# A change to a kernel

A Trainium2 kernel in raw Bass. Each change is traced through the code before it is run; then its result is given, and at the end why.

## The inputs

From the reference program:

~~~python
kernel_name = 'mk_flamingo_gated_d1_seqx_r4_6d3a7f'
~~~

The reference program's inputs, by name, type and shape:

~~~text
x: float32 [16, 128, 256]
ctx_1024: float32 [16, 128, 256]
g_xattn: float32 [1]
g_ffn: float32 [1]
L0_xattn_Wq: float32 [256, 256]
L0_xattn_Wk: float32 [256, 256]
L0_xattn_Wv: float32 [256, 256]
L0_xattn_Wo: float32 [256, 256]
L0_ffn_w1: float32 [1024, 256]
L0_ffn_conv_w: float32 [1024, 1, 3]
L0_ffn_conv_b: float32 [1024]
L0_ffn_w2: float32 [256, 1024]
~~~

## The kernel

This version passes the check below. Parts that the changes do not touch are left out, as marked.

~~~python
from contextlib import ExitStack
import concourse.bass as bass
from concourse import mybir
F32 = mybir.dt.float32
F32R = mybir.dt.float32r
BF16 = mybir.dt.bfloat16
ALU = mybir.AluOpType
ACT = mybir.ActivationFunctionType
AX = mybir.AxisListType
P = 128
NB = 16
D = 256
KD = D // P
NH = 16
DH = D // NH
HID = 1024
NC_ = HID // P
NG = 4
GH = NH // NG
ROW = P // NG
VW = DH + 1
AVW = P
PARTS = 3
SB = 4
GT = SB * P
NGRP = NB // SB
EPS_LN = 1e-5
EPS_Q = 1e-5
QMAX = 127.0
TILES = (3, 3, 2, 0)
ROUND = 12582912.0
def wait(eng, sem, value):
    if isinstance(value, int) and value <= 0:
        return
    eng.wait_ge(sem, value)
def apart(eng, passed):
    eng.sem_inc(passed, 1)
def build(nc, x, ctxT, wqT, wkT, wvT, woT, w1T, w2T, cwb, gates, out):
    with ExitStack() as stack:
        def sb(name, shape, dt=F32):
            return stack.enter_context(nc.sbuf_tensor(name, shape, dt))
        def ps(name, cols):
            return stack.enter_context(nc.psum_tensor(name, [P, cols], F32))
        def sem(name):
            return stack.enter_context(nc.semaphore(name))
        ident = sb("ident", [P, P])
        ident16 = sb("ident16", [P, P], BF16)
        ones = sb("ones", [P, P])
# ... lines 49 to 54 left out
        wq = sb("wq", [P, KD * D])
        wk = sb("wk", [P, KD * D])
        wv = sb("wv", [P, KD * D])
        wo = sb("wo", [P, KD * D])
        w1f = sb("w1f", [P, KD * HID])
        w2f = sb("w2f", [P, NC_ * D])
        w1q = sb("w1q", [P, KD * HID], BF16)
        w2q = sb("w2q", [P, NC_ * D], BF16)
        conv = sb("conv", [P, 4 * NC_])
        gate_row = sb("gate_row", [1, 2])
        gate = sb("gate", [P, 2])
        abs_sum = sb("abs_sum", [P, 2])
        w_mean = sb("w_mean", [P, 2])
        w_scale = sb("w_scale", [P, 2])
        w_deq = sb("w_deq", [P, 2])
# ... lines 70 to 78 left out
        QT = [sb(f"QT{i}", [P, KD * P]) for i in range(2)]
        KT = [sb(f"KT{i}", [P, KD * 2 * P]) for i in range(2)]
        QTr = sb("QTr", [P, KD * P], F32R)
        KTr = sb("KTr", [P, KD * 2 * P], F32R)
        V = [sb(f"V{i}", [P, (NH - 1) * VW + AVW]) for i in range(2)]
# ... lines 84 to 100 left out
        y = sb("y", [P, NGRP * NC_ * GT])
        z = [sb(f"z{i}", [P, HID]) for i in range(2)]
        zmax = [sb(f"zmax{i}", [P, 4]) for i in range(2)]
        zdeq = [sb(f"zdeq{i}", [P, 1]) for i in range(2)]
        zq = [sb(f"zq{i}", [P, HID]) for i in range(2)]
        zqT = [sb(f"zqT{i}", [P, HID], BF16) for i in range(2)]
        ps_max2 = ps("ps_max2", 1024)
# ... lines 108 to 110 left out
        ps_av = ps("ps_av", 512)
        ps_out = ps("ps_out", 512)
# ... lines 113 to 116 left out
        ps_xqT = ps_out[:, 0:PARTS * KD * P // 2].bitcast(BF16)
        ps_setup = ps_proj[:, 0:4]
        ps_z, ps_zq = ps_score, ps_proj
        ps_f = [ps_av[:, 0:D], ps_out[:, 0:D]]
        ps_zl = [ps_score, ps_max2]
        ident_zero, ident_done, ident16_done, const_done = (
            sem("ident_zero"), sem("ident_done"), sem("ident16_done"), sem("const_done"))
# ... lines 124 to 127 left out
        wk_in, wv_in, wq_in, wo_in = sem("wk_in"), sem("wv_in"), sem("wq_in"), sem("wo_in")
        small_in, gate_in, xres_in, w1_in, w2_in = (
            sem("small_in"), sem("gate_in"), sem("xres_in"), sem("w1_in"), sem("w2_in"))
        abs_done, sums_ready, gate_ready, gate_done = (
            sem("abs_done"), sem("sums_ready"), sem("gate_ready"), sem("gate_done"))
        mean_done, scale_done, deq_done, wq1_step, wq2_step = (
            sem("mean_done"), sem("scale_done"), sem("deq_done"), sem("wq1_step"), sem("wq2_step"))
        st1_done, mv1_done, var1_done, rstd1_done, xn_done = (
            sem("st1_done"), sem("mv1_done"), sem("var1_done"), sem("rstd1_done"), sem("xn_done"))
        xT_ready, xT_done, kv_ready, k_done, v_done, q_ready, q_done = (
            sem("xT_ready"), sem("xT_done"), sem("kv_ready"), sem("k_done"), sem("v_done"), sem("q_ready"), sem("q_done"))
        kr_done, qr_done, max_ready, max_done, neg_hi, neg_done, mT_ready, mT_done = (
            sem("kr_done"), sem("qr_done"), sem("max_ready"), sem("max_done"), sem("neg_hi"),
            sem("neg_done"), sem("mT_ready"), sem("mT_done"))
# ... lines 142 to 147 left out
        hi_done, rest_step, parts_done, xq_ready, xq_done = (
            sem("hi_done"), sem("rest_step"), sem("parts_done"), sem("xq_ready"), sem("xq_done"))
        h_ready, tap1_done, tap0_done, conv_done, z_done = (
            sem("h_ready"), sem("tap1_done"), sem("tap0_done"), sem("conv_done"), sem("z_done"))
        zT_ready, zmax_step, zs_done, zdeq_done, zq_done, zqT_ready, zqT_done, f_ready, res_done = (
            sem("zT_ready"), sem("zmax_step"), sem("zs_done"), sem("zdeq_done"), sem("zq_done"),
            sem("zqT_ready"), sem("zqT_done"), sem("f_ready"), sem("res_done"))
        w1q_done, w2q_done = sem("w1q_done"), sem("w2q_done")
        gp_passed, dve_passed, act_passed = sem("gp_passed"), sem("dve_passed"), sem("act_passed")
        stored, const_ones, mask_done, rest_mid = (
            sem("stored"), sem("const_ones"), sem("mask_done"), sem("rest_mid"))
# ... lines 159 to 162 left out
        def _(sp):
            def load_x(b, p):
                wait(sp, xn_done, b - 1)
                sp.dma_start(xin[p][:, :], x[bass.ds(b * P, P), :]).then_inc(x_in[p], 16)
            def load_c(b, p):
                wait(sp, kv_ready, b - 1)
                sp.dma_start(cin[p][:, :], ctxT[bass.ds(b * P, P), :]).then_inc(c_in[p], 16)
            load_x(0, 0)
            load_c(0, 0)
            tiled = "(k p) n -> p k n"
            sp.dma_start(wk[:, :].rearrange("p (k n) -> p k n", k=KD), wkT.rearrange(tiled, p=P)).then_inc(wk_in, 16)
            sp.dma_start(wv[:, :].rearrange("p (k n) -> p k n", k=KD), wvT.rearrange(tiled, p=P)).then_inc(wv_in, 16)
            sp.dma_start(wq[:, :].rearrange("p (k n) -> p k n", k=KD), wqT.rearrange(tiled, p=P)).then_inc(wq_in, 16)
            load_x(1, 1)
            load_c(1, 1)
            sp.dma_start(conv[:, :], cwb).then_inc(small_in, 16)
            sp.dma_start(gate_row[:, :], gates).then_inc(gate_in, 16)
            sp.dma_start(wo[:, :].rearrange("p (k n) -> p k n", k=KD), woT.rearrange(tiled, p=P)).then_inc(wo_in, 16)
            sp.dma_start(xres[:, :].rearrange("p (b n) -> p b n", b=NB),
                         x.rearrange("(b p) n -> p b n", p=P)).then_inc(xres_in, 16)
            sp.dma_start(w1f[:, :].rearrange("p (k n) -> p k n", k=KD), w1T.rearrange(tiled, p=P)).then_inc(w1_in, 16)
            sp.dma_start(w2f[:, :].rearrange("p (k n) -> p k n", k=NC_), w2T.rearrange(tiled, p=P)).then_inc(w2_in, 16)
            with sp.Fori(2, NB - 1, 2) as i:
                for p in range(2):
                    load_x(i + p, p)
                    load_c(i + p, p)
            with sp.Fori(0, NB) as v:
                sp.wait_ge(res_done, v + 1)
                sp.dma_start(out[bass.ds(v * P, P), :], xres[:, bass.ds(v * D, D)]).then_inc(stored, 16)
            sp.wait_ge(stored, 16 * NB)
        @block.gpsimd
        def _(gp):
            gp.memset(ident[:, :], 0.0).then_inc(ident_zero, 1)
            gp.memset(minus_half[:, :], -0.5).then_inc(const_done, 1)
            gp.memset(minus_round[:, :], -ROUND).then_inc(const_done, 1)
            gp.memset(plus_round[:, :], ROUND).then_inc(const_done, 1)
            gp.wait_ge(ident_zero, 1)
            gp.affine_select(out=ident[:, :], in_=ident[:, :], compare_op=ALU.not_equal, fill=1.0, base=0,
# ... lines 201 to 208 left out
            def inv_std1(b):
                inv_std(b, mv1, var1, rstd1, mv1_done, var1_done, rstd1_done)
            def inv_std2(b):
                inv_std(b, mv2, var2, rstd2, mv2_done, var2_done, rstd2_done)
# ... lines 213 to 220 left out
            def split(b):
                hi, mid, lo = (xpart[:, i * D:(i + 1) * D] for i in range(PARTS))
                gp.wait_ge(hi_done, b + 1)
                gp.tensor_tensor(xrest[:, :], xdq[:, :], hi, ALU.subtract).then_inc(rest_step, 1)
                gp.wait_ge(rest_step, b + 1)
                apart(gp, gp_passed)
                gp.tensor_copy(mid, xrest[:, :]).then_inc(rest_mid, 1)
                gp.wait_ge(rest_mid, b + 1)
                gp.tensor_tensor(lo, xrest[:, :], mid, ALU.subtract).then_inc(parts_done, 1)
            def step(b, p, a=True, ln=True, c=True, d=True):
                if ln:
                    inv_std1(b + 2)
                if a:
                    round_qk(b + 1, 1 - p)
                if d:
                    split(b - 2)
                if c:
                    inv_std2(b - 1)
            inv_std1(0)
            inv_std1(1)
            round_qk(0, 0)
            step(0, 0, c=False, d=False)
            step(1, 1, d=False)
            step(2, 0)
# ... lines 245 to 254 left out
        def _(pe):
            def x_transpose(b, p):
                pe.wait_ge(xn_done, b + 1)
                wait(pe, q_done, b)
                for t in range(KD):
                    mm = pe.transpose(ps_xT[:, t * P:(t + 1) * P], xn[p][:, t * P:(t + 1) * P], ident[:, :])
                mm.then_inc(xT_ready, 1)
            def project_k(b, p):
                pe.wait_ge(c_in[p], loads(b, p))
                wait(pe, v_done, b)
                for t in range(KD):
                    for k in range(KD):
                        pe.matmul(ps_k[:, t * P:(t + 1) * P], wk[:, k * D + t * P:k * D + (t + 1) * P],
                                  cin[p][:, k * P:(k + 1) * P], start=(k == 0), stop=(k == KD - 1))
            def project_v(b, p):
                for k in range(KD):
                    mm = pe.matmul(ps_v, cin[p][:, k * P:(k + 1) * P], wv[:, k * D:(k + 1) * D],
                                   start=(k == 0), stop=(k == KD - 1))
                mm.then_inc(kv_ready, 1)
            def project_q(b):
                pe.wait_ge(xT_done, b + 1)
                for t in range(KD):
                    for k in range(KD):
                        mm = pe.matmul(ps_q[:, t * P:(t + 1) * P], wq[:, k * D + t * P:k * D + (t + 1) * P],
                                       xnT[:, k * P:(k + 1) * P], start=(k == 0), stop=(k == KD - 1))
                mm.then_inc(q_ready, 1)
            def row_scores(b, g):
                pe.wait_ge(kr_done, b + 1)
                pe.wait_ge(qr_done, b + 1)
                wait(pe, max_done, NG * b + g - 1)
                rows = slice(g * ROW, (g + 1) * ROW)
                for t in range(KD):
                    mm = pe.matmul(ps_max[g % 2][:, t * 2 * P:(t + 1) * 2 * P], QTr[rows, t * P:(t + 1) * P],
                                   KTr[rows, t * 2 * P:(t + 1) * 2 * P], start=True, stop=True)
                mm.then_inc(max_ready, 1)
            def max_transpose(b):
                pe.wait_ge(neg_done, b + 1)
                wait(pe, exp_done, NG * b - 1)
                pe.transpose(ps_maxT, negmax[:, :], ident16[:, :]).then_inc(mT_ready, 1)
# ... lines 294 to 316 left out
            def att_transpose(b):
                pe.wait_ge(att_done, b + 1)
                wait(pe, xq_done, b - 1)
                for t in range(KD):
                    mm = pe.transpose(ps_aT[:, t * P:(t + 1) * P], att[:, t * P:(t + 1) * P], ident[:, :])
                mm.then_inc(aT_ready, 1)
            def project_out(b):
                pe.wait_ge(aT_done, b + 1)
                for t in range(KD):
                    mm = pe.matmul(ps_o, attT[:, t * P:(t + 1) * P], wo[:, t * D:(t + 1) * D],
                                   start=(t == 0), stop=(t == KD - 1))
                mm.then_inc(o_ready, 1)
            def part_transpose(b):
                pe.wait_ge(parts_done, b + 1)
                pe.wait_ge(x1_done, min(b + 2, NB) if isinstance(b, int) else b + 2)
                for i in range(PARTS * KD):
                    mm = pe.transpose(ps_xqT[:, i * P:(i + 1) * P], xpart[:, i * P:(i + 1) * P], ident16[:, :])
                mm.then_inc(xq_ready, 1)
            def step(b, p, a=True, c=True, d=True, extra=lambda k: None):
                n, np_ = b + 1, 1 - p
                if a:
                    x_transpose(n, np_)
                    project_k(n, np_)
                max_transpose(b)
                if a:
                    project_v(n, np_)
                    project_q(n)
                extra(0)
# ... lines 345 to 367 left out
                if a:
                    row_scores(n, 3)
            def hidden(G, c):
                wait(pe, conv_done, NC_ * G + c - 1)
                for i in range(PARTS):
                    for k in range(KD):
                        mm = pe.matmul(ps_max[c % 2], w1q[:, k * HID + c * P:k * HID + (c + 1) * P],
                                       xqT[:, bass.ds((i * KD + k) * NB * P + G * GT, GT)],
                                       start=(i == 0 and k == 0), stop=(i == PARTS - 1 and k == KD - 1))
                mm.then_inc(h_ready, 1)
            def first_tiles(k):
                if k == 0:
                    pe.wait_ge(w1q_done, 1)
                for c in (2 * k, 2 * k + 1):
                    hidden(0, c)
            pe.wait_ge(ident_done, 1)
            x_transpose(0, 0)
            pe.wait_ge(wk_in, 16)
            project_k(0, 0)
            pe.wait_ge(wv_in, 16)
            project_v(0, 0)
            pe.wait_ge(wq_in, 16)
            project_q(0)
            for g in range(NG):
                row_scores(0, g)
            pe.wait_ge(gate_in, 16)
            pe.wait_ge(const_ones, 1)
            pe.wait_ge(v_done, 1)
            pe.matmul(ps_setup[:, 0:2], ones[0:1, :], gate_row[:, :], start=True, stop=True).then_inc(gate_ready, 1)
            pe.wait_ge(ident16_done, 1)
            pe.wait_ge(pick_w_done, 1)
            pe.wait_ge(v_ones, 2)
            pe.wait_ge(gate_done, 1)
            step(0, 0, c=False, d=False)
            pe.wait_ge(wo_in, 16)
            step(1, 1, d=False)
            pe.wait_ge(abs_done, 1)
            pe.wait_ge(v_done, 3)
            pe.matmul(ps_setup[:, 2:4], ones[:, :], abs_sum[:, :], start=True, stop=True).then_inc(sums_ready, 1)
            pe.wait_ge(mean_done, 1)
            step(2, 0)
            step(3, 1)
            with pe.Fori(4, NB - 3, 2) as i:
                step(i, 0)
                step(i + 1, 1)
            step(NB - 2, 0)
            step(NB - 1, 1, a=False, extra=first_tiles)
            att_transpose(NB - 1)
            project_out(NB - 1)
            part_transpose(NB - 2)
            part_transpose(NB - 1)
            def z_transpose(G, j, bank):
                pe.wait_ge(z_done, SB * G + j + 1)
                for c in range(NC_):
                    mm = pe.transpose(bank[:, c * P:(c + 1) * P], z[j % 2][:, c * P:(c + 1) * P], ident[:, :])
                mm.then_inc(zT_ready, 1)
            def zq_transpose(G, j):
                pe.wait_ge(zq_done, SB * G + j + 1)
                for c in range(NC_):
                    mm = pe.transpose(ps_zq[:, c * P:(c + 1) * P], zq[j % 2][:, c * P:(c + 1) * P], ident[:, :])
                mm.then_inc(zqT_ready, 1)
            def project_down(G, j):
                pe.wait_ge(zqT_done, SB * G + j + 1)
                for c in range(NC_):
                    mm = pe.matmul(ps_f[j % 2], zqT[j % 2][:, c * P:(c + 1) * P], w2q[:, c * D:(c + 1) * D],
                                   start=(c == 0), stop=(c == NC_ - 1))
                mm.then_inc(f_ready, 1)
            pe.wait_ge(xq_done, NB)
            pe.wait_ge(w2q_done, 1)
            with pe.Fori(0, NGRP - 1) as G:
                tile = 0
                for j in range(SB):
                    z_transpose(G, j, ps_z)
                    for c in range(tile, tile + TILES[j]):
                        hidden(G + 1, c)
                    tile += TILES[j]
                    zq_transpose(G, j)
                    project_down(G, j)
            last = NGRP - 1
            z_transpose(last, 0, ps_zl[0])
            for j in range(SB):
                if j + 1 < SB:
                    z_transpose(last, j + 1, ps_zl[(j + 1) % 2])
                zq_transpose(last, j)
                project_down(last, j)
        @block.scalar
        def _(act):
            def x_copy(b):
                act.wait_ge(xT_ready, b + 1)
                act.activation(xnT[:, :], ps_xT, ACT.Copy).then_inc(xT_done, 1)
            def kv_copy(b, p):
                act.wait_ge(kv_ready, b + 1)
                wait(act, score_ready, NG * (b - 1))
                wait(act, kr_done, b - 1)
                for e in range(2):
                    ac = act.activation(KT[p][:, :].rearrange("p (t e k) -> p t e k", t=KD, e=2)[:, :, e, :],
                                        ps_k.rearrange("p (t k) -> p t k", t=KD), ACT.Copy,
                                        scale=head_mask[:, e:e + 1])
                ac.then_inc(k_done, 1)
                wait(act, av_ready, NG * (b - 1))
                act.activation(V[p][:, 0:NH * VW].rearrange("p (h w) -> p h w", w=VW)[:, :, 0:DH],
                               ps_v.rearrange("p (h w) -> p h w", w=DH), ACT.Copy).then_inc(v_done, 1)
            def q_copy(b, p):
                act.wait_ge(q_ready, b + 1)
                wait(act, qr_done, b - 1)
                act.activation(QT[p][:, :], ps_q, ACT.Copy).then_inc(q_done, 1)
            def max_copy(b, p):
                act.wait_ge(mT_ready, b + 1)
                act.activation(maxT[p][:, :], ps_maxT, ACT.Copy).then_inc(mT_done, 1)
            def exponent(b, g):
                act.wait_ge(score_ready, NG * b + g + 1)
                wait(act, av_ready, NG * (b - 1) + g + 1)
                act.activation(prob[g][:, :], ps_score[:, (g % 2) * 512:(g % 2 + 1) * 512], ACT.Exp,
                               scale=DH ** -0.5).then_inc(exp_done, 1)
            def att_copy(b):
                act.wait_ge(aT_ready, b + 1)
                wait(act, o_ready, b)
                act.activation(attT[:, :], ps_aT, ACT.Copy).then_inc(aT_done, 1)
            def step(b, p, a=True, c=True, extra=lambda k: None):
                n, np_ = b + 1, 1 - p
                if a:
                    x_copy(n)
                max_copy(b, p)
                if a:
                    kv_copy(n, np_)
                    q_copy(n, np_)
                extra(0)
                exponent(b, 0)
                if c:
                    att_copy(b - 1)
                exponent(b, 1)
                extra(1)
                exponent(b, 2)
                extra(2)
                exponent(b, 3)
                extra(3)
            def middle_tap(H, c):
                act.wait_ge(h_ready, NC_ * H + c + 1)
                apart(act, act_passed)
                act.activation(y[:, bass.ds((H * NC_ + c) * GT, GT)], ps_max[c % 2], ACT.Identity,
                               bias=conv[:, 4 * c + 3:4 * c + 4],
                               scale=conv[:, 4 * c + 1:4 * c + 2]).then_inc(tap1_done, 1)
            def first_tiles(k):
                for c in (2 * k, 2 * k + 1):
                    middle_tap(0, c)
            x_copy(0)
            act.wait_ge(mask_done, 1)
            act.wait_ge(v_ones, 2)
            kv_copy(0, 0)
            q_copy(0, 0)
            act.wait_ge(gate_ready, 1)
            act.activation(gate[:, :], ps_setup[:, 0:2], ACT.Tanh).then_inc(gate_done, 1)
            step(0, 0, c=False)
            act.wait_ge(w1_in, 16)
            act.activation(y[:, 0:KD * HID], w1f[:, :], ACT.Abs, accum_out=abs_sum[:, 0:1])
            act.wait_ge(w2_in, 16)
            act.activation(y[:, KD * HID:2 * KD * HID], w2f[:, :], ACT.Abs,
                           accum_out=abs_sum[:, 1:2]).then_inc(abs_done, 1)
            step(1, 1)
            step(2, 0)
            step(3, 1)
            with act.Fori(4, NB - 3, 2) as i:
                step(i, 0)
                step(i + 1, 1)
            step(NB - 2, 0)
            act.wait_ge(small_in, 16)
            step(NB - 1, 1, a=False, extra=first_tiles)
            att_copy(NB - 1)
            def silu(G, j):
                act.wait_ge(conv_done, NC_ * (G + 1))
                apart(act, act_passed)
                act.activation(z[j % 2][:, :].rearrange("p (c n) -> p c n", n=P),
                               y[:, bass.ds(G * NC_ * GT, NC_ * GT)].rearrange("p (c s n) -> p s c n", c=NC_, n=P)[:, j],
                               ACT.Silu).then_inc(z_done, 1)
            def quantise(G, j, bank):
                act.wait_ge(zs_done, SB * G + j + 1)
                act.activation(zq[j % 2][:, :], bank[:, :], ACT.Identity, bias=plus_round[:, :],
                               scale=zmax[j % 2][:, 2:3]).then_inc(zq_done, 1)
            def quantised_copy(G, j):
                act.wait_ge(zqT_ready, SB * G + j + 1)
                act.activation(zqT[j % 2][:, :], ps_zq[:, :], ACT.Identity,
                               bias=minus_round[:, :]).then_inc(zqT_done, 1)
            act.wait_ge(const_done, 3)
            silu(0, 0)
            with act.Fori(0, NGRP - 1) as G:
                tile = 0
                for j in range(SB):
                    for c in range(tile, tile + TILES[j]):
                        middle_tap(G + 1, c)
                        if c == tile:
                            quantise(G, j, ps_z)
                    if not TILES[j]:
                        quantise(G, j, ps_z)
                    tile += TILES[j]
                    silu(G + (j + 1) // SB, (j + 1) % SB)
                    quantised_copy(G, j)
            last = NGRP - 1
            for j in range(SB):
                if j + 1 < SB:
                    silu(last, j + 1)
                quantise(last, j, ps_zl[j % 2])
                quantised_copy(last, j)
        @block.vector
        def _(dve):
            def at(b):
                return xres[:, bass.ds(b * D, D)]
            def norm_stats1(b, p):
                dve.wait_ge(x_in[p], loads(b, p))
                dve.bn_stats(stats1[:, :], xin[p][:, :]).then_inc(st1_done, 1)
                dve.wait_ge(st1_done, b + 1)
                apart(dve, dve_passed)
                dve.bn_aggr(mv1[:, :], stats1[:, :]).then_inc(mv1_done, 1)
            def norm1(b, p):
                dve.wait_ge(rstd1_done, b + 1)
                wait(dve, xT_ready, b - 1)
                dve.tensor_scalar(xn[p][:, :], xin[p][:, :], mv1[:, 0:1], rstd1[:, :],
                                  ALU.subtract, ALU.mult).then_inc(xn_done, 1)
            def row_max(b, g):
                dve.wait_ge(max_ready, NG * b + g + 1)
                dve.tensor_reduce(smax[:, g * GH:(g + 1) * GH],
                                  ps_max[g % 2].rearrange("p (j k) -> p j k", j=GH),
                                  AX.X, ALU.max).then_inc(max_done, 1)
# ... lines 590 to 606 left out
            def residual1(b):
                dve.wait_ge(o_ready, b + 1)
                dve.scalar_tensor_tensor(at(b), ps_o, gate[:, 0:1], at(b), ALU.mult, ALU.add).then_inc(x1_done, 1)
                dve.wait_ge(x1_done, b + 1)
                apart(dve, dve_passed)
                dve.bn_stats(stats2[:, :], at(b)).then_inc(st2_done, 1)
                dve.wait_ge(st2_done, b + 1)
                apart(dve, dve_passed)
                dve.bn_aggr(mv2[:, :], stats2[:, :]).then_inc(mv2_done, 1)
# ... lines 616 to 638 left out
            def part_copy(b):
                dve.wait_ge(xq_ready, b + 1)
                dve.tensor_copy(xqT[:, :].rearrange("p (i n) -> p i n", n=NB * P)[:, :, bass.ds(b * P, P)],
                                ps_xqT.rearrange("p (i n) -> p i n", n=P)).then_inc(xq_done, 1)
            def step(b, p, a=True, ln=True, c=True, d=True, extra=lambda k: None):
                n = b + 1
                if ln:
                    norm_stats1(b + 2, p)
                if d:
                    quantise1(b - 2)
                if ln:
                    norm1(b + 2, p)
                extra(0)
                if a:
                    row_max(n, 0)
                if c:
                    residual1(b - 1)
                extra(1)
                if a:
                    row_max(n, 1)
                extra(2)
                if d:
                    part_copy(b - 2)
                if a:
                    row_max(n, 2)
                extra(3)
                if a:
                    row_max(n, 3)
                    negate_max(n)
                normalise(b)
            def outer_taps(H, c):
                h3 = ps_max[c % 2].rearrange("p (s n) -> p s n", n=P)
                y3 = y[:, bass.ds((H * NC_ + c) * GT, GT)].rearrange("p (s n) -> p s n", n=P)
                dve.wait_ge(tap1_done, NC_ * H + c + 1)
                dve.scalar_tensor_tensor(y3[:, :, 1:P], h3[:, :, 0:P - 1], conv[:, 4 * c:4 * c + 1], y3[:, :, 1:P],
                                         ALU.mult, ALU.add).then_inc(tap0_done, 1)
                dve.wait_ge(tap0_done, NC_ * H + c + 1)
                dve.scalar_tensor_tensor(y3[:, :, 0:P - 1], h3[:, :, 1:P], conv[:, 4 * c + 2:4 * c + 3],
                                         y3[:, :, 0:P - 1], ALU.mult, ALU.add).then_inc(conv_done, 1)
            def first_tiles(k):
                for c in (2 * k, 2 * k + 1):
                    outer_taps(0, c)
            def ternary(wf, wt, i, step_done, done):
                dve.wait_ge(scale_done, 1)
                dve.tensor_scalar(wf[:, :], wf[:, :], w_scale[:, i:i + 1], 1.0, ALU.mult, ALU.min).then_inc(step_done, 1)
                dve.wait_ge(step_done, 1)
                dve.tensor_scalar(wf[:, :], wf[:, :], -1.0, ROUND, ALU.max, ALU.add).then_inc(step_done, 1)
                dve.wait_ge(step_done, 2)
                dve.tensor_scalar(wt[:, :], wf[:, :], ROUND, None, ALU.subtract).then_inc(done, 1)
            norm_stats1(0, 0)
            norm1(0, 0)
            norm_stats1(1, 1)
            norm1(1, 1)
            dve.memset(ones[:, :], 1.0).then_inc(const_ones, 1)
            dve.memset(negmax[:, :], 0.0).then_inc(negmax_zero, 1)
            for i in range(2):
                dve.memset(V[i][:, NH * VW:], 0.0)
                dve.memset(V[i][:, 0:NH * VW].rearrange("p (h w) -> p h w", w=VW)[:, :, DH:VW], 1.0).then_inc(v_ones, 1)
            dve.wait_ge(ident_done, 1)
            dve.tensor_copy(ident16[:, :], ident[:, :]).then_inc(ident16_done, 1)
            dve.tensor_reduce(head_mask[:, :], ident[:, :].rearrange("p (g e d) -> p e g d", e=2, d=DH),
                              AX.XY, ALU.add).then_inc(mask_done, 1)
            dve.tensor_reduce(pick[:, :], ident[:, :].rearrange("p (g q s j) -> p q j g s", q=4, s=2, j=GH)[:, 0],
                              AX.XY, ALU.add).then_inc(pick_done, 1)
            dve.wait_ge(pick_done, 1)
            dve.wait_ge(const_ones, 1)
            for j in range(GH):
                ins = dve.tensor_scalar(pick_w[:, j * P:(j + 1) * P], ones[:, :], pick[:, j:j + 1], None, ALU.mult)
            ins.then_inc(pick_w_done, 1)
            for g in range(NG):
                row_max(0, g)
            dve.wait_ge(negmax_zero, 1)
            negate_max(0)
            dve.wait_ge(gate_done, 1)
            step(0, 0, c=False, d=False)
            dve.wait_ge(xres_in, 16)
            step(1, 1, d=False)
            dve.wait_ge(sums_ready, 1)
            dve.tensor_scalar(w_mean[:, :], ps_setup[:, 2:4], 1.0 / (HID * D), EPS_Q,
                              ALU.mult, ALU.max).then_inc(mean_done, 1)
            dve.wait_ge(mean_done, 1)
            dve.reciprocal(w_scale[:, :], w_mean[:, :]).then_inc(scale_done, 1)
            dve.tensor_scalar(w_deq[:, 0:1], w_mean[:, 1:2], gate[:, 1:2], 1.0 / QMAX,
                              ALU.mult, ALU.mult).then_inc(deq_done, 1)
            step(2, 0)
            ternary(w1f, w1q, 0, wq1_step, w1q_done)
            step(3, 1)
            ternary(w2f, w2q, 1, wq2_step, w2q_done)
            with dve.Fori(4, NB - 3, 2) as i:
                step(i, 0)
                step(i + 1, 1)
            step(NB - 2, 0, ln=False)
            dve.wait_ge(small_in, 16)
            step(NB - 1, 1, a=False, ln=False, extra=first_tiles)
            quantise1(NB - 2)
            residual1(NB - 1)
            part_copy(NB - 2)
            quantise1(NB - 1)
            part_copy(NB - 1)
            def token_scale(G, j, bank):
                v = SB * G + j
                dve.wait_ge(zT_ready, v + 1)
                dve.tensor_reduce(zmax[j % 2][:, 0:1], bank[:, :], AX.X, ALU.max,
                                  apply_absolute_value=True).then_inc(zmax_step, 1)
                dve.wait_ge(zmax_step, 3 * v + 1)
                dve.tensor_scalar(zmax[j % 2][:, 1:2], zmax[j % 2][:, 0:1], EPS_Q, None, ALU.max).then_inc(zmax_step, 1)
                dve.wait_ge(zmax_step, 3 * v + 2)
                dve.reciprocal(zmax[j % 2][:, 3:4], zmax[j % 2][:, 1:2]).then_inc(zmax_step, 1)
                dve.tensor_scalar(zdeq[j % 2][:, :], zmax[j % 2][:, 1:2], w_deq[:, 0:1], None, ALU.mult).then_inc(zdeq_done, 1)
                dve.wait_ge(zmax_step, 3 * v + 3)
                dve.tensor_scalar(zmax[j % 2][:, 2:3], zmax[j % 2][:, 3:4], QMAX, None, ALU.mult).then_inc(zs_done, 1)
            def residual2(G, j):
                v = SB * G + j
                dve.wait_ge(f_ready, v + 1)
                dve.wait_ge(zdeq_done, v + 1)
                dve.scalar_tensor_tensor(at(v), ps_f[j % 2], zdeq[j % 2][:, :], at(v),
                                         ALU.mult, ALU.add).then_inc(res_done, 1)
            dve.wait_ge(deq_done, 1)
            with dve.Fori(0, NGRP - 1) as G:
                tile = 0
                for j in range(SB):
                    token_scale(G, j, ps_z)
                    for c in range(tile, tile + TILES[j]):
                        outer_taps(G + 1, c)
                    tile += TILES[j]
                    residual2(G, j)
            last = NGRP - 1
            token_scale(last, 0, ps_zl[0])
            for j in range(SB):
                if j + 1 < SB:
                    token_scale(last, j + 1, ps_zl[(j + 1) % 2])
                residual2(last, j)
def kernel(x, ctx_1024, g_xattn, g_ffn, L0_xattn_Wq, L0_xattn_Wk, L0_xattn_Wv, L0_xattn_Wo,
           L0_ffn_w1, L0_ffn_conv_w, L0_ffn_conv_b, L0_ffn_w2):
    import numpy as np
# ... lines 774 to 794 left out
    aps = [nc.dram_tensor(k, v.shape, F32, kind="ExternalInput").ap() for k, v in arrays.items()]
    out = nc.dram_tensor("out", (NB * P, D), F32, kind="ExternalOutput").ap()
# ... lines 797 to 800 left out
~~~

## The check

Each version is built for the chip and then run in the instruction-level simulator with its race detector on. The run must end, and the outputs must be finite and agree with the reference within bounds. A version can fail by a data race, a semaphore race, a deadlock, NaN or inf, wrong values, a read of memory that it has not written, or a refusal by the build. The simulator fills memory that was never written with NaN and refuses most reads of bytes that still belong to an earlier tile.

## Change 1, to the kernel above

~~~diff
--- before.py
+++ after.py
@@ -27,7 +27,9 @@
 EPS_LN = 1e-5
 EPS_Q = 1e-5
 QMAX = 127.0
-TILES = (3, 3, 2, 0)
+TILES = (3, 2, 2, 1)
+WARM = 14
+PIECES = 4
 ROUND = 12582912.0
 def wait(eng, sem, value):
     if isinstance(value, int) and value <= 0:
@@ -101,7 +103,7 @@
         y = sb("y", [P, NGRP * NC_ * GT])
         z = [sb(f"z{i}", [P, HID]) for i in range(2)]
         zmax = [sb(f"zmax{i}", [P, 4]) for i in range(2)]
-        zdeq = [sb(f"zdeq{i}", [P, 1]) for i in range(2)]
+        zdeq = [sb(f"zdeq{i}", [P, 1]) for i in range(SB)]
         zq = [sb(f"zq{i}", [P, HID]) for i in range(2)]
         zqT = [sb(f"zqT{i}", [P, HID], BF16) for i in range(2)]
         ps_max2 = ps("ps_max2", 1024)
@@ -117,7 +119,7 @@
         ps_xqT = ps_out[:, 0:PARTS * KD * P // 2].bitcast(BF16)
         ps_setup = ps_proj[:, 0:4]
         ps_z, ps_zq = ps_score, ps_proj
-        ps_f = [ps_av[:, 0:D], ps_out[:, 0:D]]
+        ps_f = ps_av[:, 0:D]
         ps_zl = [ps_score, ps_max2]
         ident_zero, ident_done, ident16_done, const_done = (
             sem("ident_zero"), sem("ident_done"), sem("ident16_done"), sem("const_done"))
@@ -152,7 +154,7 @@
         zT_ready, zmax_step, zs_done, zdeq_done, zq_done, zqT_ready, zqT_done, f_ready, res_done = (
             sem("zT_ready"), sem("zmax_step"), sem("zs_done"), sem("zdeq_done"), sem("zq_done"),
             sem("zqT_ready"), sem("zqT_done"), sem("f_ready"), sem("res_done"))
-        w1q_done, w2q_done = sem("w1q_done"), sem("w2q_done")
+        w1q_done, w2q_done, zqT_half = sem("w1q_done"), sem("w2q_done"), sem("zqT_half")
         gp_passed, dve_passed, act_passed = sem("gp_passed"), sem("dve_passed"), sem("act_passed")
         stored, const_ones, mask_done, rest_mid = (
             sem("stored"), sem("const_ones"), sem("mask_done"), sem("rest_mid"))
@@ -167,22 +169,28 @@
             def load_c(b, p):
                 wait(sp, kv_ready, b - 1)
                 sp.dma_start(cin[p][:, :], ctxT[bass.ds(b * P, P), :]).then_inc(c_in[p], 16)
+            tiled = "(k p) n -> p k n"
+            def load_w(dst, src, k, done):
+                sp.dma_start(dst[:, :].rearrange("p (k n) -> p k n", k=k), src.rearrange(tiled, p=P)).then_inc(done, 16)
             load_x(0, 0)
             load_c(0, 0)
-            tiled = "(k p) n -> p k n"
-            sp.dma_start(wk[:, :].rearrange("p (k n) -> p k n", k=KD), wkT.rearrange(tiled, p=P)).then_inc(wk_in, 16)
-            sp.dma_start(wv[:, :].rearrange("p (k n) -> p k n", k=KD), wvT.rearrange(tiled, p=P)).then_inc(wv_in, 16)
-            sp.dma_start(wq[:, :].rearrange("p (k n) -> p k n", k=KD), wqT.rearrange(tiled, p=P)).then_inc(wq_in, 16)
+            load_w(wk, wkT, KD, wk_in)
+            load_w(wv, wvT, KD, wv_in)
+            load_w(wq, wqT, KD, wq_in)
             load_x(1, 1)
             load_c(1, 1)
+            sp.dma_start(gate_row[:, :], gates).then_inc(gate_in, 16)
+            load_w(w1f, w1T, KD, w1_in)
+            load_x(2, 0)
+            load_w(w2f, w2T, NC_, w2_in)
+            load_w(wo, woT, KD, wo_in)
+            load_c(2, 0)
+            load_x(3, 1)
             sp.dma_start(conv[:, :], cwb).then_inc(small_in, 16)
-            sp.dma_start(gate_row[:, :], gates).then_inc(gate_in, 16)
-            sp.dma_start(wo[:, :].rearrange("p (k n) -> p k n", k=KD), woT.rearrange(tiled, p=P)).then_inc(wo_in, 16)
             sp.dma_start(xres[:, :].rearrange("p (b n) -> p b n", b=NB),
                          x.rearrange("(b p) n -> p b n", p=P)).then_inc(xres_in, 16)
-            sp.dma_start(w1f[:, :].rearrange("p (k n) -> p k n", k=KD), w1T.rearrange(tiled, p=P)).then_inc(w1_in, 16)
-            sp.dma_start(w2f[:, :].rearrange("p (k n) -> p k n", k=NC_), w2T.rearrange(tiled, p=P)).then_inc(w2_in, 16)
-            with sp.Fori(2, NB - 1, 2) as i:
+            load_c(3, 1)
+            with sp.Fori(4, NB - 1, 2) as i:
                 for p in range(2):
                     load_x(i + p, p)
                     load_c(i + p, p)
@@ -238,7 +246,6 @@
                     inv_std2(b - 1)
             inv_std1(0)
             inv_std1(1)
-            round_qk(0, 0)
             step(0, 0, c=False, d=False)
             step(1, 1, d=False)
             step(2, 0)
@@ -332,13 +339,13 @@
                 for i in range(PARTS * KD):
                     mm = pe.transpose(ps_xqT[:, i * P:(i + 1) * P], xpart[:, i * P:(i + 1) * P], ident16[:, :])
                 mm.then_inc(xq_ready, 1)
-            def step(b, p, a=True, c=True, d=True, extra=lambda k: None):
+            def step(b, p, a=True, proj=True, c=True, d=True, extra=lambda k: None):
                 n, np_ = b + 1, 1 - p
-                if a:
+                if a and proj:
                     x_transpose(n, np_)
                     project_k(n, np_)
                 max_transpose(b)
-                if a:
+                if a and proj:
                     project_v(n, np_)
                     project_q(n)
                 extra(0)
@@ -377,10 +384,12 @@
                 mm.then_inc(h_ready, 1)
             def first_tiles(k):
                 if k == 0:
-                    pe.wait_ge(w1q_done, 1)
+                    pe.wait_ge(w1q_done, PIECES)
                 for c in (2 * k, 2 * k + 1):
                     hidden(0, c)
             pe.wait_ge(ident_done, 1)
+            for i in range(WARM):
+                pe.matmul(ps_av[:, 0:P], ident[:, :], ident[:, :], start=True, stop=True)
             x_transpose(0, 0)
             pe.wait_ge(wk_in, 16)
             project_k(0, 0)
@@ -388,23 +397,28 @@
             project_v(0, 0)
             pe.wait_ge(wq_in, 16)
             project_q(0)
-            for g in range(NG):
-                row_scores(0, g)
+            project_k(1, 1)
+            x_transpose(1, 1)
+            row_scores(0, 0)
+            project_v(1, 1)
+            row_scores(0, 1)
+            project_q(1)
+            row_scores(0, 2)
+            row_scores(0, 3)
             pe.wait_ge(gate_in, 16)
             pe.wait_ge(const_ones, 1)
-            pe.wait_ge(v_done, 1)
-            pe.matmul(ps_setup[:, 0:2], ones[0:1, :], gate_row[:, :], start=True, stop=True).then_inc(gate_ready, 1)
+            pe.wait_ge(v_done, 2)
+            pe.matmul(ps_setup[:, 0:2], ones[0:1, :], gate_row[:, :], start=True, stop=True)
+            pe.wait_ge(abs_done, 1)
+            pe.matmul(ps_setup[:, 2:4], ones[:, :], abs_sum[:, :], start=True, stop=True).then_inc(sums_ready, 1)
             pe.wait_ge(ident16_done, 1)
             pe.wait_ge(pick_w_done, 1)
             pe.wait_ge(v_ones, 2)
+            step(0, 0, proj=False, c=False, d=False)
+            pe.wait_ge(wo_in, 16)
             pe.wait_ge(gate_done, 1)
-            step(0, 0, c=False, d=False)
-            pe.wait_ge(wo_in, 16)
+            pe.wait_ge(mean_done, 1)
             step(1, 1, d=False)
-            pe.wait_ge(abs_done, 1)
-            pe.wait_ge(v_done, 3)
-            pe.matmul(ps_setup[:, 2:4], ones[:, :], abs_sum[:, :], start=True, stop=True).then_inc(sums_ready, 1)
-            pe.wait_ge(mean_done, 1)
             step(2, 0)
             step(3, 1)
             with pe.Fori(4, NB - 3, 2) as i:
@@ -412,10 +426,6 @@
                 step(i + 1, 1)
             step(NB - 2, 0)
             step(NB - 1, 1, a=False, extra=first_tiles)
-            att_transpose(NB - 1)
-            project_out(NB - 1)
-            part_transpose(NB - 2)
-            part_transpose(NB - 1)
             def z_transpose(G, j, bank):
                 pe.wait_ge(z_done, SB * G + j + 1)
                 for c in range(NC_):
@@ -426,30 +436,52 @@
                 for c in range(NC_):
                     mm = pe.transpose(ps_zq[:, c * P:(c + 1) * P], zq[j % 2][:, c * P:(c + 1) * P], ident[:, :])
                 mm.then_inc(zqT_ready, 1)
-            def project_down(G, j):
+            def project_down(G, j, split=False):
+                wait(pe, res_done, SB * G + j)
                 pe.wait_ge(zqT_done, SB * G + j + 1)
+                if split:
+                    pe.wait_ge(zqT_half, j + 1)
                 for c in range(NC_):
-                    mm = pe.matmul(ps_f[j % 2], zqT[j % 2][:, c * P:(c + 1) * P], w2q[:, c * D:(c + 1) * D],
+                    mm = pe.matmul(ps_f, zqT[j % 2][:, c * P:(c + 1) * P], w2q[:, c * D:(c + 1) * D],
                                    start=(c == 0), stop=(c == NC_ - 1))
                 mm.then_inc(f_ready, 1)
-            pe.wait_ge(xq_done, NB)
-            pe.wait_ge(w2q_done, 1)
-            with pe.Fori(0, NGRP - 1) as G:
+            def slots(G, extra=lambda j, k: None):
                 tile = 0
                 for j in range(SB):
                     z_transpose(G, j, ps_z)
-                    for c in range(tile, tile + TILES[j]):
+                    hidden(G + 1, tile)
+                    extra(j, 0)
+                    if j > 0:
+                        project_down(G, j - 1)
+                    for c in range(tile + 1, tile + TILES[j]):
                         hidden(G + 1, c)
                     tile += TILES[j]
+                    extra(j, 1)
                     zq_transpose(G, j)
-                    project_down(G, j)
+                project_down(G, SB - 1)
+            def last_sequences(j, k):
+                if (j, k) == (0, 0):
+                    att_transpose(NB - 1)
+                if (j, k) == (0, 1):
+                    project_out(NB - 1)
+                if (j, k) == (1, 0):
+                    part_transpose(NB - 2)
+                if (j, k) == (2, 1):
+                    part_transpose(NB - 1)
+            pe.wait_ge(w2q_done, PIECES)
+            slots(0, last_sequences)
+            pe.wait_ge(xq_done, NB)
+            with pe.Fori(1, NGRP - 1) as G:
+                slots(G)
             last = NGRP - 1
             z_transpose(last, 0, ps_zl[0])
             for j in range(SB):
                 if j + 1 < SB:
                     z_transpose(last, j + 1, ps_zl[(j + 1) % 2])
+                if j > 0:
+                    project_down(last, j - 1, split=True)
                 zq_transpose(last, j)
-                project_down(last, j)
+            project_down(last, SB - 1, split=True)
         @block.scalar
         def _(act):
             def x_copy(b):
@@ -483,12 +515,12 @@
                 act.wait_ge(aT_ready, b + 1)
                 wait(act, o_ready, b)
                 act.activation(attT[:, :], ps_aT, ACT.Copy).then_inc(aT_done, 1)
-            def step(b, p, a=True, c=True, extra=lambda k: None):
+            def step(b, p, a=True, proj=True, c=True, extra=lambda k: None):
                 n, np_ = b + 1, 1 - p
-                if a:
+                if a and proj:
                     x_copy(n)
                 max_copy(b, p)
-                if a:
+                if a and proj:
                     kv_copy(n, np_)
                     q_copy(n, np_)
                 extra(0)
@@ -515,14 +547,17 @@
             act.wait_ge(v_ones, 2)
             kv_copy(0, 0)
             q_copy(0, 0)
-            act.wait_ge(gate_ready, 1)
-            act.activation(gate[:, :], ps_setup[:, 0:2], ACT.Tanh).then_inc(gate_done, 1)
-            step(0, 0, c=False)
             act.wait_ge(w1_in, 16)
             act.activation(y[:, 0:KD * HID], w1f[:, :], ACT.Abs, accum_out=abs_sum[:, 0:1])
+            x_copy(1)
+            kv_copy(1, 1)
+            q_copy(1, 1)
             act.wait_ge(w2_in, 16)
             act.activation(y[:, KD * HID:2 * KD * HID], w2f[:, :], ACT.Abs,
                            accum_out=abs_sum[:, 1:2]).then_inc(abs_done, 1)
+            act.wait_ge(sums_ready, 1)
+            act.activation(gate[:, :], ps_setup[:, 0:2], ACT.Tanh).then_inc(gate_done, 1)
+            step(0, 0, proj=False, c=False)
             step(1, 1)
             step(2, 0)
             step(3, 1)
@@ -532,7 +567,6 @@
             step(NB - 2, 0)
             act.wait_ge(small_in, 16)
             step(NB - 1, 1, a=False, extra=first_tiles)
-            att_copy(NB - 1)
             def silu(G, j):
                 act.wait_ge(conv_done, NC_ * (G + 1))
                 apart(act, act_passed)
@@ -543,30 +577,40 @@
                 act.wait_ge(zs_done, SB * G + j + 1)
                 act.activation(zq[j % 2][:, :], bank[:, :], ACT.Identity, bias=plus_round[:, :],
                                scale=zmax[j % 2][:, 2:3]).then_inc(zq_done, 1)
-            def quantised_copy(G, j):
+            def quantised_copy(G, j, n=HID):
                 act.wait_ge(zqT_ready, SB * G + j + 1)
-                act.activation(zqT[j % 2][:, :], ps_zq[:, :], ACT.Identity,
+                act.activation(zqT[j % 2][:, 0:n], ps_zq[:, 0:n], ACT.Identity,
                                bias=minus_round[:, :]).then_inc(zqT_done, 1)
             act.wait_ge(const_done, 3)
-            silu(0, 0)
-            with act.Fori(0, NGRP - 1) as G:
+            def slots(G, extra=lambda j, k: None):
                 tile = 0
                 for j in range(SB):
-                    for c in range(tile, tile + TILES[j]):
+                    middle_tap(G + 1, tile)
+                    extra(j, 0)
+                    quantise(G, j, ps_z)
+                    if j + 1 < SB:
+                        silu(G, j + 1)
+                    for c in range(tile + 1, tile + TILES[j]):
                         middle_tap(G + 1, c)
-                        if c == tile:
-                            quantise(G, j, ps_z)
-                    if not TILES[j]:
-                        quantise(G, j, ps_z)
+                    if j + 1 == SB:
+                        silu(G + 1, 0)
                     tile += TILES[j]
-                    silu(G + (j + 1) // SB, (j + 1) % SB)
+                    extra(j, 1)
                     quantised_copy(G, j)
+            def last_sequences(j, k):
+                if (j, k) == (0, 0):
+                    att_copy(NB - 1)
+            silu(0, 0)
+            slots(0, last_sequences)
+            with act.Fori(1, NGRP - 1) as G:
+                slots(G)
             last = NGRP - 1
+            silu(last, 1)
             for j in range(SB):
-                if j + 1 < SB:
-                    silu(last, j + 1)
                 quantise(last, j, ps_zl[j % 2])
-                quantised_copy(last, j)
+                if j + 2 < SB:
+                    silu(last, j + 2)
+                quantised_copy(last, j, HID // 2)
         @block.vector
         def _(dve):
             def at(b):
@@ -678,13 +722,15 @@
             def first_tiles(k):
                 for c in (2 * k, 2 * k + 1):
                     outer_taps(0, c)
-            def ternary(wf, wt, i, step_done, done):
+            def ternary(k, wf, wt, i, step_done, done):
+                n = KD * HID // PIECES
+                wf, wt = wf[:, k * n:(k + 1) * n], wt[:, k * n:(k + 1) * n]
                 dve.wait_ge(scale_done, 1)
-                dve.tensor_scalar(wf[:, :], wf[:, :], w_scale[:, i:i + 1], 1.0, ALU.mult, ALU.min).then_inc(step_done, 1)
-                dve.wait_ge(step_done, 1)
-                dve.tensor_scalar(wf[:, :], wf[:, :], -1.0, ROUND, ALU.max, ALU.add).then_inc(step_done, 1)
-                dve.wait_ge(step_done, 2)
-                dve.tensor_scalar(wt[:, :], wf[:, :], ROUND, None, ALU.subtract).then_inc(done, 1)
+                dve.tensor_scalar(wf, wf, w_scale[:, i:i + 1], 1.0, ALU.mult, ALU.min).then_inc(step_done, 1)
+                dve.wait_ge(step_done, 2 * k + 1)
+                dve.tensor_scalar(wf, wf, -1.0, ROUND, ALU.max, ALU.add).then_inc(step_done, 1)
+                dve.wait_ge(step_done, 2 * k + 2)
+                dve.tensor_scalar(wt, wf, ROUND, None, ALU.subtract).then_inc(done, 1)
             norm_stats1(0, 0)
             norm1(0, 0)
             norm_stats1(1, 1)
@@ -705,36 +751,33 @@
             for j in range(GH):
                 ins = dve.tensor_scalar(pick_w[:, j * P:(j + 1) * P], ones[:, :], pick[:, j:j + 1], None, ALU.mult)
             ins.then_inc(pick_w_done, 1)
+            dve.wait_ge(k_done, 1)
+            dve.tensor_copy(KTr[:, :], KT[0][:, :]).then_inc(kr_done, 1)
+            dve.wait_ge(q_done, 1)
+            dve.tensor_copy(QTr[:, :], QT[0][:, :]).then_inc(qr_done, 1)
             for g in range(NG):
                 row_max(0, g)
             dve.wait_ge(negmax_zero, 1)
             negate_max(0)
-            dve.wait_ge(gate_done, 1)
             step(0, 0, c=False, d=False)
-            dve.wait_ge(xres_in, 16)
-            step(1, 1, d=False)
             dve.wait_ge(sums_ready, 1)
             dve.tensor_scalar(w_mean[:, :], ps_setup[:, 2:4], 1.0 / (HID * D), EPS_Q,
                               ALU.mult, ALU.max).then_inc(mean_done, 1)
             dve.wait_ge(mean_done, 1)
+            dve.wait_ge(gate_done, 1)
             dve.reciprocal(w_scale[:, :], w_mean[:, :]).then_inc(scale_done, 1)
             dve.tensor_scalar(w_deq[:, 0:1], w_mean[:, 1:2], gate[:, 1:2], 1.0 / QMAX,
                               ALU.mult, ALU.mult).then_inc(deq_done, 1)
-            step(2, 0)
-            ternary(w1f, w1q, 0, wq1_step, w1q_done)
-            step(3, 1)
-            ternary(w2f, w2q, 1, wq2_step, w2q_done)
+            dve.wait_ge(xres_in, 16)
+            step(1, 1, d=False)
+            step(2, 0, extra=lambda k: ternary(k, w1f, w1q, 0, wq1_step, w1q_done))
+            step(3, 1, extra=lambda k: ternary(k, w2f, w2q, 1, wq2_step, w2q_done))
             with dve.Fori(4, NB - 3, 2) as i:
                 step(i, 0)
                 step(i + 1, 1)
             step(NB - 2, 0, ln=False)
             dve.wait_ge(small_in, 16)
             step(NB - 1, 1, a=False, ln=False, extra=first_tiles)
-            quantise1(NB - 2)
-            residual1(NB - 1)
-            part_copy(NB - 2)
-            quantise1(NB - 1)
-            part_copy(NB - 1)
             def token_scale(G, j, bank):
                 v = SB * G + j
                 dve.wait_ge(zT_ready, v + 1)
@@ -744,30 +787,53 @@
                 dve.tensor_scalar(zmax[j % 2][:, 1:2], zmax[j % 2][:, 0:1], EPS_Q, None, ALU.max).then_inc(zmax_step, 1)
                 dve.wait_ge(zmax_step, 3 * v + 2)
                 dve.reciprocal(zmax[j % 2][:, 3:4], zmax[j % 2][:, 1:2]).then_inc(zmax_step, 1)
-                dve.tensor_scalar(zdeq[j % 2][:, :], zmax[j % 2][:, 1:2], w_deq[:, 0:1], None, ALU.mult).then_inc(zdeq_done, 1)
+                dve.tensor_scalar(zdeq[j][:, :], zmax[j % 2][:, 1:2], w_deq[:, 0:1], None, ALU.mult).then_inc(zdeq_done, 1)
                 dve.wait_ge(zmax_step, 3 * v + 3)
                 dve.tensor_scalar(zmax[j % 2][:, 2:3], zmax[j % 2][:, 3:4], QMAX, None, ALU.mult).then_inc(zs_done, 1)
             def residual2(G, j):
                 v = SB * G + j
                 dve.wait_ge(f_ready, v + 1)
                 dve.wait_ge(zdeq_done, v + 1)
-                dve.scalar_tensor_tensor(at(v), ps_f[j % 2], zdeq[j % 2][:, :], at(v),
+                dve.scalar_tensor_tensor(at(v), ps_f, zdeq[j][:, :], at(v),
                                          ALU.mult, ALU.add).then_inc(res_done, 1)
             dve.wait_ge(deq_done, 1)
-            with dve.Fori(0, NGRP - 1) as G:
+            def slots(G, extra=lambda j, k: None):
                 tile = 0
                 for j in range(SB):
                     token_scale(G, j, ps_z)
-                    for c in range(tile, tile + TILES[j]):
+                    outer_taps(G + 1, tile)
+                    extra(j, 0)
+                    if j > 0:
+                        residual2(G, j - 1)
+                    for c in range(tile + 1, tile + TILES[j]):
                         outer_taps(G + 1, c)
                     tile += TILES[j]
-                    residual2(G, j)
+                    extra(j, 1)
+                residual2(G, SB - 1)
+            def last_sequences(j, k):
+                if (j, k) == (0, 0):
+                    quantise1(NB - 2)
+                if (j, k) == (0, 1):
+                    residual1(NB - 1)
+                if (j, k) == (1, 1):
+                    part_copy(NB - 2)
+                    quantise1(NB - 1)
+                if (j, k) == (2, 1):
+                    part_copy(NB - 1)
+            slots(0, last_sequences)
+            with dve.Fori(1, NGRP - 1) as G:
+                slots(G)
             last = NGRP - 1
             token_scale(last, 0, ps_zl[0])
             for j in range(SB):
                 if j + 1 < SB:
                     token_scale(last, j + 1, ps_zl[(j + 1) % 2])
-                residual2(last, j)
+                if j > 0:
+                    residual2(last, j - 1)
+                dve.wait_ge(zqT_ready, SB * last + j + 1)
+                dve.tensor_scalar(zqT[j % 2][:, HID // 2:HID], ps_zq[:, HID // 2:HID], ROUND, None,
+                                  ALU.subtract).then_inc(zqT_half, 1)
+            residual2(last, SB - 1)
 def kernel(x, ctx_1024, g_xattn, g_ffn, L0_xattn_Wq, L0_xattn_Wk, L0_xattn_Wv, L0_xattn_Wo,
            L0_ffn_w1, L0_ffn_conv_w, L0_ffn_conv_b, L0_ffn_w2):
     import numpy as np
~~~

### Trace

1. The diff, in order.
- TILES becomes (3, 2, 2, 1), and WARM and PIECES are new. zdeq gets four buffers, ps_f becomes one ps_av view, and zqT_half is new.
- SP: w1f and w2f load earlier, loads for b=2,3 are peeled, and the loop starts at 4.
- GpSimd: `round_qk(0, 0)` goes. DVE copies KT[0] and QT[0] into KTr and QTr.
- PE: warm matmuls into ps_av, projections of sequence 1 hoisted, both setup matmuls together, the tail sequences folded into `slots(0, ...)`, and project_down delayed by a slot.
- ACT: the same hoists, tanh behind sums_ready, silu moved, half-width last copies.
- DVE: mean after step 0, ternary in four pieces, the second zqT half in the last group.

2. SP. Does a load block one that its own wait needs? `load_x(2, 0)` needs xn_done 1 and `load_c(2, 0)` needs kv_ready 1. Both follow from x, c, wk and wv loads issued earlier. `load_x(3, 1)` needs xn_done 2 and `load_c(3, 1)` kv_ready 2; project_v(1) needs c_in[1] and v_done 1 only. The loop then runs 4, 6, ..., 14, so each block loads once.

3. KTr and QTr for b=0. DVE waits k_done 1, copies, increments kr_done; likewise q_done 1 and qr_done. Before that DVE has issued the V memsets and mask_done that ACT's kv_copy(0) needs, so no cycle. Can GpSimd's round_qk(1) supply the first count? Its body is left out. Its reuse of KTr must follow the reads of row_scores(0), and those wait for kr_done 1. kv_copy(2) waits kr_done 1 before replacing KT[0], covering the DVE read.

4. Which banks does ps_proj give k, v, q and xT? The view lines are left out, but the printed PSUM tensors (1024 columns for max2, score and proj; 512 for av and out) fill eight banks. In the earlier order project_k and project_v could run beside x_copy, and project_q beside kv_copy. Hence k and v must lie apart from xT and q. Now project_k(1, 1) can run beside q_copy(0); those banks differ, and `wait(pe, v_done, 1)` protects k and v. x_transpose(1, 1) waits q_done 1, and project_q(1) waits xT_done 2.

5. Hoisted order. PE row_scores(0,0) needs the DVE copies; project_v(1) needs nothing new; row_scores(0,2) needs max_done 1, and row_max(0,0) follows the copies. ACT does x_copy(1) after Abs of w1f, whose load precedes any blocked load. kv_copy(1) has thresholds of 0 and score_ready 0, skipped. No cycle.

6. Setup bank. The first matmul waits v_done 2, freeing the k and v bank; that columns 0:4 lie there is suggested by that wait, not printed. The second follows abs_done. Its start flag clears bits, not the first pair's data, by the Trainium skill's PSUM page. gate_ready has no remaining waiter.

7. ACT's tanh reads ps_setup[:, 0:2] and DVE's mean reads [:, 2:4], both after sums_ready. The PSUM page counts two readers of one bank as a collision. Are they ordered? DVE reads only after step(0), which ends in normalise(0). That consumes the AV result, which needs probabilities from `exponent(0, g)`, and ACT issues those after tanh on its strict FIFO queue. The normalise body is left out, but its wait for the AV result, not printed, gives the order. PE then waits gate_done and mean_done before step(1) writes ps_proj, and step(0, proj=False) does not write it.

8. gate and w_deq. DVE waits gate_done before w_deq and before residual1(0) in step(1). w_scale is guarded by scale_done. w1f and w2f are changed only after scale_done, hence after both Abs reads.

9. Ternary. n = 2048 // 4 = 512. k=0 waits 1 and 2, k=3 waits 7 and 8; each piece adds two steps. Extras run k=0..3, so w1q_done and w2q_done reach 4 = PIECES.

10. Warm matmuls write ps_av after ident_done; nobody reads it, and later PE writes follow in order. Operands are SBUF fp32.

11. slots(0), first slot. PE: z_transpose(0,0) waits z_done 1; silu(0,0) is after the last exponent on ACT, so ps_score is free. hidden(1,0) waits conv_done 7, whose last bank-0 user is c=6. It reads xqT sequences 4..7; att_transpose(14) already waited xq_done 13. att_transpose(15) waits att_done 16 and xq_done 14, supplied by part_copy(13) in DVE step 15. ACT then does att_copy(15), DVE quantise1(14), and at (0,1) project_out meets residual1(15).

12. Slots 1 and 2. part_transpose(14) needs parts_done 15 and x1_done 16, both from slot 0's DVE work and split(14). DVE then does residual2(0), part_copy(14), quantise1(15); PE part_transpose(15) sits at (2,1), needing parts 16. DVE order of these five calls is unchanged, so GpSimd's left-out tail meets the same sequence. `pe.wait_ge(xq_done, NB)` precedes groups that read sequences 8..15.

13. ps_f alone. project_down(0,0) writes ps_av after att_done 16 (normalise finished) and x1_done 16, so any attention reader is past. project_down(G,j) waits res_done 4G+j, which is residual2 of the previous token tile; at (0,0) it is zero and skipped. At G=1, j=0 it is 4, from the residual2(0,3) after the slot loop. zdeq[j] is rewritten only by DVE after its own residual2 of the previous group, and read behind zdeq_done.

14. z, zmax, ps_zq in the middle groups. silu(G,j+1) follows quantise(G,j), so z_done frees ps_z for z_transpose(j+1). silu(G+1,0) waits conv_done 8(G+2); tile 7 is handled at j=3 beforehand on PE and ACT, and DVE's outer_taps(G+1,7) needs only tap1_done. zq_transpose(j) follows project_down(j-1), which waited for the copy out of ps_zq.

15. Last group. silu(3,1) precedes the loop; silu(3,2) follows quantise(3,0), silu(3,3) follows quantise(3,1), so ps_score and ps_max2 are free at their z_transposes. ACT reads ps_zq[:, 0:512], DVE [:, 512:1024]: different banks. Counts: DVE waits zqT_ready 13..16, and zqT_half goes 1..4; project_down(3, j) waits both 13+j and j+1. The next zq_transpose is behind that. zqT[j % 2] is rewritten after zq_transpose(j), itself after project_down(j-2) in PE order. DVE writes bf16 in SBUF, exact integers after subtracting ROUND.

16. Last-group cycle check at j=1: DVE token_scale(2) needs silu(2), ACT's j=0 work; residual2(0) needs project_down(0), needing zqT_half 1 from DVE's j=0. All are earlier, so it advances.

17. No fault is found. The riskiest new access is the pair of reads of ps_setup, closed by step(0)'s chain through exponent and normalise before `tensor_scalar(w_mean...)`. The residue is the unprinted PSUM views and round_qk. The forecast is a pass.

Verdict before the run: it passes the check (chance of passing: 83 in 100).

### Result

The version passed the check.

## Why change 1 passed

A near version failed with a data race:

~~~text
RaceCondition: Single-core race (core 0)
READ(zdeq0) without proper synchronization with prior op WRITE(zdeq0) which is DVE instruction #577, but this READ is only synchronized with DVE instructions through #576.
Prior Instruction I-3562 : DVE TensorScalarPtr out=[dt.float32@zdeq0_set:[[1, 128], [1, 1]]] in=[dt.float32@zmax0_set+1:[[4, 128], [1, 1]], dt.float32@w_deq_set:[[2, 128], [1, 1]]] op0=AluOpType.mult reverse0=False op1=AluOpType.bypass reverse1=False apply_transpose=False is_tensor_scalar_addr=False is_scalar_tensor_tensor=False is_tensor_tensor_scan=False negate_second_output=False  update:S[zdeq_done]++1
[cut]
~~~

From that version to this one:

~~~diff
--- before.py
+++ after.py
@@ -104,5 +104,5 @@
         z = [sb(f"z{i}", [P, HID]) for i in range(2)]
         zmax = [sb(f"zmax{i}", [P, 4]) for i in range(2)]
-        zdeq = [sb(f"zdeq{i}", [P, 1]) for i in range(2)]
+        zdeq = [sb(f"zdeq{i}", [P, 1]) for i in range(SB)]
         zq = [sb(f"zq{i}", [P, HID]) for i in range(2)]
         zqT = [sb(f"zqT{i}", [P, HID], BF16) for i in range(2)]
@@ -788,5 +788,5 @@
                 dve.wait_ge(zmax_step, 3 * v + 2)
                 dve.reciprocal(zmax[j % 2][:, 3:4], zmax[j % 2][:, 1:2]).then_inc(zmax_step, 1)
-                dve.tensor_scalar(zdeq[j % 2][:, :], zmax[j % 2][:, 1:2], w_deq[:, 0:1], None, ALU.mult).then_inc(zdeq_done, 1)
+                dve.tensor_scalar(zdeq[j][:, :], zmax[j % 2][:, 1:2], w_deq[:, 0:1], None, ALU.mult).then_inc(zdeq_done, 1)
                 dve.wait_ge(zmax_step, 3 * v + 3)
                 dve.tensor_scalar(zmax[j % 2][:, 2:3], zmax[j % 2][:, 3:4], QMAX, None, ALU.mult).then_inc(zs_done, 1)
@@ -795,5 +795,5 @@
                 dve.wait_ge(f_ready, v + 1)
                 dve.wait_ge(zdeq_done, v + 1)
-                dve.scalar_tensor_tensor(at(v), ps_f, zdeq[j % 2][:, :], at(v),
+                dve.scalar_tensor_tensor(at(v), ps_f, zdeq[j][:, :], at(v),
                                          ALU.mult, ALU.add).then_inc(res_done, 1)
             dve.wait_ge(deq_done, 1)
~~~

The easiest place to break is the last group, where the residual trails the scale by two tiles. At j=1, DVE issues `token_scale(last, j + 1, ...)` for v=14, then `residual2(last, j - 1)` for v=12. In the passing version these use zdeq[2] and zdeq[0]. `zdeq = [sb(f"zdeq{i}", [P, 1]) for i in range(SB)]` with both `zdeq[j]` uses keeps them apart. In `slots` the lag is one tile, so two buffers would do there.

With `zdeq[j % 2]` both would be zdeq0. residual2 for v=12 waits only `zdeq_done` 13, while the v=14 write is increment 15. `dve.wait_ge(zmax_step, 3 * v + 3)` (45) covers the reciprocal issued just before that write, which fits the message: synchronised through #576, prior write #577. The message prints the write but cuts the reader, so the pair v=14/v=12 is likely.

The rule, from the message: a read needs synchronisation with the prior write of the same buffer, on DVE too. The Trainium skill's Vector engine page also says the DRAIN does not make a same-engine read after write safe. A wait alone would not help: v=12 needs its own scale, and the code's order puts v=14's over it, so wrong values are likely on a chip (not run).

The trace in hindsight. Step 13 decided this risk: zdeq[j] is rewritten only after its residual2 of the previous group. It did not work through the two-tile lag, and step 17 ranked ps_setup first.
False steps: step 2, "project_v(1) needs c_in[1] and v_done 1 only": on PE it also sits behind wq_in, xn_done 2, q_done 1, kr_done 1 and qr_done 1. Step 4, "the printed PSUM tensors": the declarations of ps_score and ps_proj are left out; their 1024 columns are inferred. Step 14, "needs only tap1_done": `outer_taps` also waits `tap0_done`.
Steps 3, 4, 6, 7 and 12 rested partly on left-out lines; the pass settles them for the simulator only.

To carry over. When a software pipeline delays a consumer, count for each loop, the peeled last group included, how many producer writes are issued before that consumer reads. The per-tile buffers must outnumber the tiles by which the consumer trails, because otherwise a later tile's write goes over the same buffer before that read; a wait on the consumer's own tile count does not cover that write, and a wait alone would not help.
